# Deeper software pipelining of the attention sums phase: longer look-ahead, four-slot one-hot and value tiles, and re-aliased scratch

A Trainium2 kernel in raw Bass, reviewed for correctness before it was run.

## The reference

~~~python
import numpy as np
import jax
import jax.numpy as jnp
def _softmax(x, axis=-1):
    return jax.nn.softmax(x, axis=axis)
def _gelu(x):
    return jax.nn.gelu(x, approximate=True)
def _silu(x):
    return jax.nn.silu(x)
def _sigmoid(x):
    return jax.nn.sigmoid(x)
def _layernorm(x, axis=-1, eps=1e-05):
    m = jnp.mean(x, axis=axis, keepdims=True)
    v = jnp.var(x, axis=axis, keepdims=True)
    return (x - m) / jnp.sqrt(v + eps)
def _scatter_add(tgt, idx, src, axis=0):
    return tgt.at[idx].add(src)
def _segment_sum(src, seg, n):
    return jax.ops.segment_sum(src, seg, n)
kernel_name = 'mk_gnn_resnorm_d4_gnn_r32_81050b'
def setup_inputs(seed: int=0):
    np.random.seed(seed)
    _w = jnp.asarray
    def _rec_inputs():
        import jax
        import jax.numpy as jnp
        _gk = jax.random.key(seed)
        x = -0.000202 + 1 * jax.random.normal(jax.random.fold_in(_gk, 1), (3125, 64), jnp.float32)
        src = jax.random.randint(jax.random.fold_in(_gk, 2), (100000,), 0, 3125, jnp.int32)
        dst = jax.random.randint(jax.random.fold_in(_gk, 3), (100000,), 0, 3125, jnp.int32)
        _o = jnp.argsort(dst, stable=True)
        src = src[_o]
        dst = dst[_o]
        edge_attr_32 = 0.000196303 + 1.00016 * jax.random.normal(jax.random.fold_in(_gk, 12), (100000, 32), jnp.float32)
        edge_attr_64 = -8.513e-05 + 0.999844 * jax.random.normal(jax.random.fold_in(_gk, 13), (100000, 64), jnp.float32)
        return (x, src, dst, edge_attr_32, edge_attr_64)
    x, src, dst, edge_attr_32, edge_attr_64 = _rec_inputs()
    def _L0_gnn_setup():
        import jax, jax.numpy as jnp
        import numpy as np
        N, D, E, ED, L = (3125, 64, 25000, 32, 5)
        LN_EPS = 1e-05
        def _leaky(x):
            return jax.nn.leaky_relu(x, negative_slope=0.1)
        key = jax.random.key(seed)
        ks = jax.random.split(key, 16)
        s = 0.05
        return {'x': jax.random.normal(ks[0], (N, D), dtype=jnp.float32), 'edge_index': jax.random.randint(ks[1], (2, E), 0, N, dtype=jnp.int64), 'edge_attr': jax.random.normal(ks[2], (E, ED), dtype=jnp.float32), 'W1': jax.random.normal(ks[3], (L, D, 2 * D), dtype=jnp.float32) * s, 'b1': jnp.zeros((L, 2 * D), dtype=jnp.float32), 'W2': jax.random.normal(ks[4], (L, 2 * D, D), dtype=jnp.float32) * s, 'b2': jnp.zeros((L, D), dtype=jnp.float32), 'We1': jax.random.normal(ks[5], (L, ED, D), dtype=jnp.float32) * s, 'be1': jnp.zeros((L, D), dtype=jnp.float32), 'We2': jax.random.normal(ks[6], (L, D, D), dtype=jnp.float32) * s, 'be2': jnp.zeros((L, D), dtype=jnp.float32), 'res_w': jnp.ones((L,), dtype=jnp.float32), 'dot_scale': jnp.ones((L,), dtype=jnp.float32), 'ln_g': jnp.ones((L, D), dtype=jnp.float32), 'ln_b': jnp.zeros((L, D), dtype=jnp.float32)}
    _L0_gnn_all = _L0_gnn_setup()
    _L0_gnn_in = {k: v for k, v in _L0_gnn_all.items() if k in ('W1', 'b1', 'W2', 'b2', 'We1', 'be1', 'We2', 'be2', 'res_w', 'dot_scale', 'ln_g', 'ln_b')}
    del _L0_gnn_all
    def _L1_gnn_setup():
        import jax, jax.numpy as jnp
        import numpy as np
        N_NODES = 3125
        N_EDGES = 1250000
        D_IN = 64
        D_OUT = 64
        key = jax.random.key(seed)
        k1, k2, k3, k4 = jax.random.split(key, 4)
        features = jax.random.normal(k1, (N_NODES, D_IN), dtype=jnp.float32)
        limit = float(np.sqrt(6.0 / (D_IN + D_OUT)))
        weight = jax.random.uniform(k2, (D_IN, D_OUT), minval=-limit, maxval=limit, dtype=jnp.float32)
        bias = jnp.zeros((D_OUT,), dtype=jnp.float32)
        src = jax.random.randint(k3, (N_EDGES,), 0, N_NODES, dtype=jnp.int32)
        dst = jax.random.randint(k4, (N_EDGES,), 0, N_NODES, dtype=jnp.int32)
        return {'features': features, 'weight': weight, 'bias': bias, 'src': src, 'dst': dst, 'n_nodes': N_NODES}
    _L1_gnn_all = _L1_gnn_setup()
    _L1_gnn_in = {k: v for k, v in _L1_gnn_all.items() if k in ('weight', 'bias')}
    del _L1_gnn_all
    def _L2_gnn_setup():
        import jax, jax.numpy as jnp
        import numpy as np
        N, E, D, H, C = (50000, 25000, 64, 2, 64)
        def _transformer_conv(x, src, dst, wq, bq, wk, bk, wv, bv, ws, bs):
            n = x.shape[0]
            q = (x @ wq + bq).reshape(n, H, C)
            k = (x @ wk + bk).reshape(n, H, C)
            v = (x @ wv + bv).reshape(n, H, C)
            qi = q[dst]
            kj = k[src]
            vj = v[src]
            alpha = jnp.einsum('ehc,ehc->eh', qi, kj) / jnp.sqrt(jnp.asarray(C, x.dtype))
            amax = jax.ops.segment_max(alpha, dst, num_segments=n)
            amax = jnp.where(jnp.isfinite(amax), amax, 0.0)
            ex = jnp.exp(alpha - amax[dst])
            denom = jax.ops.segment_sum(ex, dst, num_segments=n)
            a = ex / (denom[dst] + 1e-16)
            out = jax.ops.segment_sum(a[:, :, None] * vj, dst, num_segments=n)
            out = out.mean(axis=1)
            return out + x @ ws + bs
        key = jax.random.key(seed)
        ks = jax.random.split(key, 20)
        x = jax.random.normal(ks[0], (N, D), dtype=jnp.float32)
        edge_index = jax.random.randint(ks[1], (2, E), 0, N, dtype=jnp.int64)
        s = 1.0 / np.sqrt(D)
        def lin(k, din, dout):
            return jax.random.uniform(k, (din, dout), jnp.float32, -s, s)
        inp = {'x': x, 'edge_index': edge_index}
        i = 2
        for l, din in ((1, D), (2, C)):
            for nm, dout in (('wq', H * C), ('wk', H * C), ('wv', H * C), ('ws', C)):
                inp[f'l{l}_{nm}'] = lin(ks[i], din, dout)
                i += 1
                inp[f"l{l}_{nm.replace('w', 'b')}"] = jnp.zeros((dout,), jnp.float32)
        return inp
    _L2_gnn_all = _L2_gnn_setup()
    _L2_gnn_in = {k: v for k, v in _L2_gnn_all.items() if k in ('l1_wq', 'l1_bq', 'l1_wk', 'l1_bk', 'l1_wv', 'l1_bv', 'l1_ws', 'l1_bs', 'l2_wq', 'l2_bq', 'l2_wk', 'l2_bk', 'l2_wv', 'l2_bv', 'l2_ws', 'l2_bs')}
    del _L2_gnn_all
    def _L3_gnn_setup():
        import jax, jax.numpy as jnp
        import numpy as np
        N_NODES = 3125
        N_EDGES = 40000
        D_FEAT = 64
        EPS = 0.0
        key = jax.random.key(seed)
        k1, k2, k3, k4 = jax.random.split(key, 4)
        return {'node_inputs': jax.random.normal(k1, (N_NODES, D_FEAT), dtype=jnp.float32), 'edge_inputs': jax.random.normal(k2, (N_EDGES, D_FEAT), dtype=jnp.float32), 'src': jax.random.randint(k3, (N_EDGES,), 0, N_NODES, dtype=jnp.int32), 'dst': jax.random.randint(k4, (N_EDGES,), 0, N_NODES, dtype=jnp.int32)}
    _L3_gnn_all = _L3_gnn_setup()
    _L3_gnn_in = {k: v for k, v in _L3_gnn_all.items() if k in ()}
    del _L3_gnn_all
    return {'x': x, 'src': src, 'dst': dst, 'edge_attr_32': edge_attr_32, 'edge_attr_64': edge_attr_64, 'L0_gnn_W1': _L0_gnn_in['W1'], 'L0_gnn_b1': _L0_gnn_in['b1'], 'L0_gnn_W2': _L0_gnn_in['W2'], 'L0_gnn_b2': _L0_gnn_in['b2'], 'L0_gnn_We1': _L0_gnn_in['We1'], 'L0_gnn_be1': _L0_gnn_in['be1'], 'L0_gnn_We2': _L0_gnn_in['We2'], 'L0_gnn_be2': _L0_gnn_in['be2'], 'L0_gnn_res_w': _L0_gnn_in['res_w'], 'L0_gnn_dot_scale': _L0_gnn_in['dot_scale'], 'L0_gnn_ln_g': _L0_gnn_in['ln_g'], 'L0_gnn_ln_b': _L0_gnn_in['ln_b'], 'L1_gnn_weight': _L1_gnn_in['weight'], 'L1_gnn_bias': _L1_gnn_in['bias'], 'L2_gnn_l1_wq': _L2_gnn_in['l1_wq'], 'L2_gnn_l1_bq': _L2_gnn_in['l1_bq'], 'L2_gnn_l1_wk': _L2_gnn_in['l1_wk'], 'L2_gnn_l1_bk': _L2_gnn_in['l1_bk'], 'L2_gnn_l1_wv': _L2_gnn_in['l1_wv'], 'L2_gnn_l1_bv': _L2_gnn_in['l1_bv'], 'L2_gnn_l1_ws': _L2_gnn_in['l1_ws'], 'L2_gnn_l1_bs': _L2_gnn_in['l1_bs'], 'L2_gnn_l2_wq': _L2_gnn_in['l2_wq'], 'L2_gnn_l2_bq': _L2_gnn_in['l2_bq'], 'L2_gnn_l2_wk': _L2_gnn_in['l2_wk'], 'L2_gnn_l2_bk': _L2_gnn_in['l2_bk'], 'L2_gnn_l2_wv': _L2_gnn_in['l2_wv'], 'L2_gnn_l2_bv': _L2_gnn_in['l2_bv'], 'L2_gnn_l2_ws': _L2_gnn_in['l2_ws'], 'L2_gnn_l2_bs': _L2_gnn_in['l2_bs']}
def reference(x, src, dst, edge_attr_32, edge_attr_64, L0_gnn_W1, L0_gnn_b1, L0_gnn_W2, L0_gnn_b2, L0_gnn_We1, L0_gnn_be1, L0_gnn_We2, L0_gnn_be2, L0_gnn_res_w, L0_gnn_dot_scale, L0_gnn_ln_g, L0_gnn_ln_b, L1_gnn_weight, L1_gnn_bias, L2_gnn_l1_wq, L2_gnn_l1_bq, L2_gnn_l1_wk, L2_gnn_l1_bk, L2_gnn_l1_wv, L2_gnn_l1_bv, L2_gnn_l1_ws, L2_gnn_l1_bs, L2_gnn_l2_wq, L2_gnn_l2_bq, L2_gnn_l2_wk, L2_gnn_l2_bk, L2_gnn_l2_wv, L2_gnn_l2_bv, L2_gnn_l2_ws, L2_gnn_l2_bs):
    import jax
    import jax.numpy as jnp
    def _L0_gnn_ref(x, edge_index, edge_attr, W1, b1, W2, b2, We1, be1, We2, be2, res_w, dot_scale, ln_g, ln_b):
        import jax, jax.numpy as jnp
        import numpy as np
        N, D, E, ED, L = (3125, 64, 25000, 32, 5)
        LN_EPS = 1e-05
        def _leaky(x):
            return jax.nn.leaky_relu(x, negative_slope=0.1)
        src, dst = (edge_index[0], edge_index[1])
        n = x.shape[0]
        for l in range(W1.shape[0]):
            h = _leaky(x @ W1[l] + b1[l]) @ W2[l] + b2[l]
            e = _leaky(edge_attr @ We1[l] + be1[l]) @ We2[l] + be2[l]
            msg = h[src] * e * dot_scale[l]
            agg = jax.ops.segment_sum(msg, dst, num_segments=n)
            out = x + agg * res_w[l]
            mu = jnp.mean(out, axis=-1, keepdims=True)
            var = jnp.mean(jnp.square(out - mu), axis=-1, keepdims=True)
            x = (out - mu) * jax.lax.rsqrt(var + LN_EPS) * ln_g[l] + ln_b[l]
        return x
    def _L1_gnn_ref(features, weight, bias, src, dst, n_nodes):
        import jax, jax.numpy as jnp
        import numpy as np
        N_NODES = 3125
        N_EDGES = 1250000
        D_IN = 64
        D_OUT = 64
        ones_e = jnp.ones(src.shape[0], dtype=features.dtype)
        deg_out = jnp.maximum(jax.ops.segment_sum(ones_e, src, num_segments=n_nodes), 1.0)
        deg_in = jnp.maximum(jax.ops.segment_sum(ones_e, dst, num_segments=n_nodes), 1.0)
        h = features * (deg_out ** (-0.5))[:, None] @ weight
        rst = jax.ops.segment_sum(h[src], dst, num_segments=n_nodes)
        rst = rst * (deg_in ** (-0.5))[:, None] + bias
        return rst
    def _L2_gnn_ref(x, edge_index, l1_wq, l1_bq, l1_wk, l1_bk, l1_wv, l1_bv, l1_ws, l1_bs, l2_wq, l2_bq, l2_wk, l2_bk, l2_wv, l2_bv, l2_ws, l2_bs):
        import jax, jax.numpy as jnp
        import numpy as np
        N, E, D, H, C = (50000, 25000, 64, 2, 64)
        def _transformer_conv(x, src, dst, wq, bq, wk, bk, wv, bv, ws, bs):
            n = x.shape[0]
            q = (x @ wq + bq).reshape(n, H, C)
            k = (x @ wk + bk).reshape(n, H, C)
            v = (x @ wv + bv).reshape(n, H, C)
            qi = q[dst]
            kj = k[src]
            vj = v[src]
            alpha = jnp.einsum('ehc,ehc->eh', qi, kj) / jnp.sqrt(jnp.asarray(C, x.dtype))
            amax = jax.ops.segment_max(alpha, dst, num_segments=n)
            amax = jnp.where(jnp.isfinite(amax), amax, 0.0)
            ex = jnp.exp(alpha - amax[dst])
            denom = jax.ops.segment_sum(ex, dst, num_segments=n)
            a = ex / (denom[dst] + 1e-16)
            out = jax.ops.segment_sum(a[:, :, None] * vj, dst, num_segments=n)
            out = out.mean(axis=1)
            return out + x @ ws + bs
        src, dst = (edge_index[0], edge_index[1])
        h = _transformer_conv(x, src, dst, l1_wq, l1_bq, l1_wk, l1_bk, l1_wv, l1_bv, l1_ws, l1_bs)
        h = _transformer_conv(h, src, dst, l2_wq, l2_bq, l2_wk, l2_bk, l2_wv, l2_bv, l2_ws, l2_bs)
        return h
    def _L3_gnn_ref(node_inputs, edge_inputs, src, dst):
        import jax, jax.numpy as jnp
        import numpy as np
        N_NODES = 3125
        N_EDGES = 40000
        D_FEAT = 64
        EPS = 0.0
        msgs = jax.nn.relu(node_inputs[src] + edge_inputs)
        agg = jax.ops.segment_sum(msgs, dst, num_segments=node_inputs.shape[0])
        return (1.0 + EPS) * node_inputs + agg
    edge_index = jnp.stack([src, dst])
    x = _layernorm(x + _L0_gnn_ref(x, edge_index, edge_attr_32, L0_gnn_W1, L0_gnn_b1, L0_gnn_W2, L0_gnn_b2, L0_gnn_We1, L0_gnn_be1, L0_gnn_We2, L0_gnn_be2, L0_gnn_res_w, L0_gnn_dot_scale, L0_gnn_ln_g, L0_gnn_ln_b), axis=-1)
    x = _layernorm(x + _L1_gnn_ref(x, L1_gnn_weight, L1_gnn_bias, src, dst, 3125), axis=-1)
    x = _layernorm(x + _L2_gnn_ref(x, edge_index, L2_gnn_l1_wq, L2_gnn_l1_bq, L2_gnn_l1_wk, L2_gnn_l1_bk, L2_gnn_l1_wv, L2_gnn_l1_bv, L2_gnn_l1_ws, L2_gnn_l1_bs, L2_gnn_l2_wq, L2_gnn_l2_bq, L2_gnn_l2_wk, L2_gnn_l2_bk, L2_gnn_l2_wv, L2_gnn_l2_bv, L2_gnn_l2_ws, L2_gnn_l2_bs), axis=-1)
    x = _layernorm(x + _L3_gnn_ref(x, edge_attr_64, src, dst), axis=-1)
    return x
_drawn_inputs = setup_inputs
def setup_inputs(seed=0):
    import zlib
    import numpy as np
    out = dict(_drawn_inputs(seed))
    spreads = {'L0_gnn_b1': (0.0, 0.1),
     'L0_gnn_b2': (0.0, 0.1),
     'L0_gnn_be1': (0.0, 0.1),
     'L0_gnn_be2': (0.0, 0.1),
     'L0_gnn_res_w': (1.0, 0.2),
     'L0_gnn_dot_scale': (1.0, 0.2),
     'L0_gnn_ln_g': (1.0, 0.2),
     'L0_gnn_ln_b': (0.0, 0.1),
     'L1_gnn_bias': (0.0, 0.1),
     'L2_gnn_l1_bq': (0.0, 0.8),
     'L2_gnn_l1_bk': (0.0, 0.8),
     'L2_gnn_l1_bv': (0.0, 0.1),
     'L2_gnn_l1_bs': (0.0, 0.1),
     'L2_gnn_l2_bq': (0.0, 0.8),
     'L2_gnn_l2_bk': (0.0, 0.8),
     'L2_gnn_l2_bv': (0.0, 0.1),
     'L2_gnn_l2_bs': (0.0, 0.1)}
    factors = {'edge_attr_32': 2.799,
     'L2_gnn_l1_wq': 8.0,
     'L2_gnn_l1_wk': 7.891,
     'L2_gnn_l2_wq': 8.0,
     'L2_gnn_l2_wk': 8.0}
    for name, (base, spread) in spreads.items():
        noise = np.random.default_rng([zlib.crc32(name.encode()), seed]).standard_normal(out[name].shape)
        drawn = base * np.exp(spread * noise) if base else spread * noise
        out[name] = jnp.asarray(drawn.astype(out[name].dtype))
    for name, factor in factors.items():
        out[name] = (out[name] * factor).astype(out[name].dtype)
    return out
~~~

## The kernel before

This version passed the check below.

Parts that the change does not touch are left out, as marked.

~~~python
from contextlib import ExitStack
import concourse.bass as bass
from concourse import mybir
ALU = mybir.AluOpType
ACT = mybir.ActivationFunctionType
F32 = mybir.dt.float32
BF16 = mybir.dt.bfloat16
I32 = mybir.dt.int32
U32 = mybir.dt.uint32
AX_X = mybir.AxisListType.X
P = 128
N = 3125
D = 64
E = 100000
DA = 32
LAYERS = 5
HEADS = 2
W = -(-N // P)
NP = W * P
TAIL = N - (W - 1) * P
EP = 125
ET = E // EP
GROUP = 2 * P
NG = -(-(E // GROUP + W) // 8) * 8
SLOTS = NG * GROUP
NB = 2 * NG
NI = NG // 2
U = 4
TRIPS = NI // U
UB = 4 * U
ROW = D + DA + 2
SRC_AT, DST_AT = D + DA, D + DA + 1
ST = 10
S_STEPS = ET // ST
IDX = NI + U
LAGS = (-1, 0, 1, 3)
CH = 4
CHUNKS = [(a, min(a + CH, W)) for a in range(0, W, CH)]
NCH = len(CHUNKS)
HC = HEADS * D
AW = HC + HEADS
QKVS = 3 * HC + D
PARTS = 3
PARTS_W = W * HEADS * PARTS
LN_EPS = 1e-5
FAR = -1e30
FILL = 32
BIGW = (NI + 1) * P
class Chain:
    def __init__(self, eng, sem, base=0):
        self.eng, self.sem, self.base, self.n = eng, sem, base, 0
    def __call__(self, ins):
        self.n += 1
        ins.then_inc(self.sem, 1)
        self.eng.wait_ge(self.sem, self.base + self.n)
def graph_kernel(nc, x_in, src_in, dst_in, a32_in, a64_in, w1_in, b1_in, w2_in, b2_in, we1_in, be1_in,
                 we2_in, be2_in, resw_in, dots_in, lng_in, lnb_in, gw_in, gb_in, conv_in, out):
    with ExitStack() as ctx:
        def sb(name, shape, dt=F32):
            return ctx.enter_context(nc.sbuf_tensor(name, shape, dt))
        def sem(name):
            return ctx.enter_context(nc.semaphore(name))
        def dram(name, shape, dt=F32):
            return nc.dram_tensor(name, shape, dt, kind="Internal").ap()
        rows = dram("rows", (SLOTS, ROW))
        htab = dram("htab", (NP, D))
        kvtab = dram("kvtab", (NP, 2 * HC))
        vslot = dram("vslot", (NI, P, 4 * HC))
        dstT = dram("dstT", (NB, P), BF16)
        big = sb("big", [P, BIGW])
# ... lines 71 to 76 left out
        srcidx = sb("srcidx", [P, NB + 4 * U], U32)
        dstl = sb("dstl", [P, NB])
        idx = sb("idx", [P, U, 4], U32)
        g = sb("g", [P, U, 4, D])
        oh = sb("oh", [P, 2, 4, P])
        msg = sb("msg", [P, 2, 4, D])
        eb = sb("eb", [P, 4, D])
        hb = sb("hb", [P, 2, 512])
        hid = sb("hid", [P, 2, 512])
        iota = sb("iota", [P, P])
        iotap = sb("iotap", [P, 1])
        ident = sb("ident", [P, P])
        zero = sb("zero", [P, 512])
        win = sb("win", [1, len(LAGS), NG + 2 * U], I32)
        deg = sb("deg", [P, 2, W])
        st = sb("st", [P, 8, W])
# ... lines 93 to 99 left out
        def carver():
            at = [0]
            def carve(*shape, dt=F32):
# ... lines 103 to 105 left out
                words = n // 2 if dt == BF16 else n
                v = big[:, at[0]:at[0] + words]
                at[0] += words
                assert at[0] <= BIGW
                if dt != F32:
                    v = v.bitcast(dt)
# ... lines 112 to 135 left out
        gacc = carve(NG)
        fill = carve(FILL * ROW)
        stage = carve(2, ST, ROW)
        sidx = carve(2, ST, dt=U32)
        low = [[carve(ST, P, dt=BF16) for _ in range(2)] for _ in range(2)]
        high = [[carve(ST, W + 1, dt=BF16) for _ in range(2)] for _ in range(2)]
        carve = carver()
        q = carve(W, HC)
        skip = carve(W, D)
        acc = carve(W, AW)
        kv = carve(U, 4, 2 * HC)
        ohT = carve(2, 512)
        ohTb = carve(2, 512, dt=BF16)
        far = carve(U, 512)
        prod = carve(8, D)
        al = carve(U, 8)
        alpha = carve(NI * 8)
        alT = carve(2, P)
        pick = carve(8, P)
        dbc = carve(U, 512, dt=BF16)
        gmax = carve(2, 4)
        nmax = carve(W * HEADS)
        rest = carve(W * HEADS)
        parts = carve(PARTS_W, dt=BF16)
        wcat = carve(QKVS)
        bcat = carve(QKVS)
        vbuf = carve(U, 4 * HC)
        vm = carve(2, 4, AW)
        msum = carve(2, 8)
        dif = carve(2, 8)
        den = carve(W, HEADS)
        away = far.rearrange("p (u c) (k m) -> p u (c k) m", u=2, k=4)[:, :, 0:4, :]
        kvs = vbuf.rearrange("p u (c f) -> p (u c) f", c=2).rearrange("p (k w) f -> p k w f", k=2)
        carve = carver()
        a64 = carve(U, 4, D)
        sum3 = carve(2, 4, D)
        rowst = work[:, :, :, :].rearrange("p k w f -> p (k w f)")[:, 0:2 * UB * ROW].rearrange("p (u c r) -> p u c r", u=2, c=UB)
        turned = tab[:, :, :].rearrange("p w f -> p (w f)").bitcast(BF16)
        pacc = ctx.enter_context(nc.psum_tensor("pacc", [P, 2048], F32))
        pA = ctx.enter_context(nc.psum_tensor("pA", [P, 512], F32))
        pB = ctx.enter_context(nc.psum_tensor("pB", [P, 512], F32))
        pC = ctx.enter_context(nc.psum_tensor("pC", [P, 512], F32))
        pD = ctx.enter_context(nc.psum_tensor("pD", [P, 512], F32))
        pT = [pC, pD]
        pAB = [pA, pB]
        pspread = [pacc[:, 0:1024], pacc[:, 1024:2048]]
        ended = sem("ended")
        const_ready = sem("const_ready")
        p_chain = sem("p_chain")
        x_loaded = sem("x_loaded")
        ids_loaded = sem("ids_loaded")
        filled = sem("filled")
        v_chain = sem("v_chain")
        w_chain = sem("w_chain")
        s_chain = sem("s_chain")
        counted = sem("counted")
        crossed = sem("crossed")
        stage_loaded = [sem(f"stage_loaded{r}") for r in range(2)]
        stage_ready = sem("stage_ready")
# ... lines 195 to 260 left out
        PHASES = ["sorted", "unpacked", "L0", "L1", "scores0", "sums0", "conv0", "scores1", "sums1", "conv1"]
# ... lines 262 to 264 left out
        def back(t, r, k):
            return (t, r - k) if r >= k else (t - 1, r - k + U)
        def ahead(t, r, k):
            return (t, r + k) if r + k < U else (t + 1, r + k - U)
        def windows(engine, t, lag):
            _, v = nc.values_load_multi_w_load_instructions(
                win[0:1, LAGS.index(lag), bass.ds(t * (2 * U), 2 * U)], engines=(engine,), min_val=0, max_val=W - 1)
            return lambda r, k: v[2 * r + k]
        PE, DVE = mybir.EngineType.PE, mybir.EngineType.DVE
# ... lines 274 to 282 left out
        WEIGHT_DMAS = 16 + 1
        TURNS = [(a, min(a + P, NB)) for a in range(0, NB, P)]
        SCORES = [LAYERS + 1, LAYERS + 2]
        @block.sync
        def _(sp):
# ... lines 288 to 325 left out
            with sp.Fori(0, LAYERS) as l:
# ... lines 327 to 338 left out
                for k, v in enumerate((resw_in, dots_in)):
                    sp.dma_start(cols[:, 2 + k:3 + k], layer(v).rearrange("(o u) -> o u", u=1).to_broadcast([P, 1])).then_inc(weights, 16)
                for k, v in enumerate((b2_in, be2_in, lng_in, lnb_in)):
                    sp.dma_start(rowb[:, k, :], layer(v).to_broadcast([P, D])).then_inc(weights, 16)
                sp.wait_ge(tab_ready, l * NCH + NCH)
                sp.dma_start(nodes(htab), tab[:, :, :]).then_inc(tab_stored, 16)
# ... lines 345 to 351 left out
            def load_dst(t, r):
                sp.dma_start(dbc[:, r, :], dst_v[bass.ds(t * U + r, 1), :].to_broadcast([P, 512])).then_inc(dbc_loaded[r], 16)
            for n in range(2):
                for k in range(4):
                    w = HC if k < 3 else D
                    sp.dma_start(wcat[0:D, k * HC:k * HC + w], conv[n][2 * k]).then_inc(conv_loaded, 16)
                    sp.dma_start(bcat[:, k * HC:k * HC + w], row_of(conv[n][2 * k + 1], w)).then_inc(conv_loaded, 16)
                for k, (a, b) in enumerate(CHUNKS):
                    sp.wait_ge(kvs_ready, n * NCH + k + 1)
                    sp.dma_start(nodes(kvtab)[:, a:b, :], kvs[:, k % 2, 0:b - a, :]).then_inc(kvs_stored[k % 2], 16)
                def store_v(t, r):
                    sp.wait_ge(gathered[r], (t + SCORES[n] * TRIPS) * 64 + 64)
                    sp.dma_start(vslot[bass.ds(t * U + r, 1)].rearrange("i p (c f) -> (i p) c f", c=4),
                                 kv[:, r, :, HC:2 * HC]).then_inc(v_stored[r], 16)
                for r in range(U):
                    load_dst(0, r)
# ... lines 368 to 407 left out
        def _(pool):
# ... lines 409 to 466 left out
            for n in range(2):
                for k in range(2):
                    pool.wait_ge(kvs_stored[k], 16 * (n + 1) * len(CHUNKS[k::2]))
                def step(t, r, first):
                    pool.wait_ge(idx_ready, t * U + (SCORES[n] * IDX + r + 1))
                    if not first:
# ... lines 473 to 490 left out
        def _(act):
# ... lines 492 to 505 left out
            barrier(act, "unpacked")
            def copy_turned(first):
                for k, (a, b) in enumerate(CHUNKS):
                    act.wait_ge(n_turned, first + (k + 1))
                    act.copy(xT[:, a * P:b * P], pT[k % 2][0:D, 0:(b - a) * P]).then_inc(n_copied, 1)
            with act.Fori(0, LAYERS) as l:
                copy_turned(l * NCH)
                act.wait_ge(weights, l * (16 * WEIGHT_DMAS) + 16 * WEIGHT_DMAS)
                for k, (a, b) in enumerate(CHUNKS):
                    act.wait_ge(n_up, l * NCH + (k + 1))
                    n = (b - a) * P
                    act.activation(hb[:, k % 2, 0:n], pacc[:, (k % 2) * 512:(k % 2) * 512 + n], ACT.Identity, bias=cols[:, 0:1]).then_inc(n_biased, 1)
                with act.Fori(0, TRIPS) as t:
                    for r in range(U):
                        act.wait_ge(e_up, l * (NI + 1) + t * U + (r + 1))
                        act.activation(hb[:, 0, 0:2 * P], pA[:, 0:2 * P], ACT.Identity, bias=cols[:, 1:2]).then_inc(e_biased, 1)
                root(l + 1)
            root(LAYERS + 1)
            barrier(act, "L0")
            copy_turned(LAYERS * NCH)
            root(LAYERS + 2)
            barrier(act, "L1")
            act.wait_ge(const_ready, 2)
            for n in range(2):
                copy_turned((LAYERS + 1 + n) * NCH)
                def far_of(t, r):
                    act.wait_ge(ohT_ready, t * U + (r + 1 + 2 * n * NI))
                    act.activation(far[:, r, :], ohT[:, r % 2, :], ACT.Copy, scale=-FAR, bias=FAR).then_inc(far_ready, 1)
                def step(t, r, last):
                    act.wait_ge(al_ready, t * U + (r + 1 + n * NI))
                    act.copy(alpha[:, bass.ds((t * U + r) * 8, 8)], al[:, r, :])
                    act.wait_ge(al_turned, t * U + (r + 1 + n * NI))
                    act.copy(alT[0:8, r % 2, :], pT[r % 2][0:8, 0:P]).then_inc(al_copied, 1)
                    if not (last and r == U - 1):
                        far_of(*ahead(t, r, 1))
                far_of(0, 0)
                with act.Fori(0, TRIPS - 1) as t:
                    for r in range(U):
                        step(t, r, False)
                for r in range(U):
                    step(TRIPS - 1, r, True)
                barrier(act, f"scores{n}")
                def trip(t, first):
                    for r in range(U):
                        act.wait_ge(dif_ready, t * U + (r + 1 + n * NI))
                        act.activation(vm[:, r % 2, :, HC:AW], dif[:, r % 2, :].rearrange("p (c h) -> p c h", h=HEADS), ACT.Exp, scale=float(D) ** -0.5).then_inc(ex_ready, 1)
                        if not (first and r < 2):
                            act.wait_ge(sums_ready, t * U + (r - 1 + n * NI))
                        for c in range(4):
                            last = act.activation(away[:, r % 2, c, :], iota[:, :], ACT.Abs, scale=-1.0,
                                                  bias=dstl[:, bass.ds((t * U + r) * 4 + c, 1)])
                        last.then_inc(away_ready, 1)
                        act.wait_ge(away_ready, t * U + (r + 1 + n * NI))
                        act.activation(oh[:, r % 2, :, :], away[:, r % 2, :, :], ACT.Relu, scale=-1.0, bias=1.0).then_inc(hot_ready, 1)
                trip(0, True)
                with act.Fori(1, TRIPS) as t:
                    trip(t, False)
                barrier(act, f"sums{n}")
                if n == 1:
                    root(LAYERS + 3)
                barrier(act, f"conv{n}")
            with act.Fori(0, TRIPS) as t:
                for r in range(U):
                    act.wait_ge(sum_ready, t * U + (r + 1))
                    act.activation(msg[:, r % 2, :, :], sum3[:, r % 2, :, :], ACT.Relu).then_inc(msg_ready, 1)
            root(LAYERS + 4)
        @block.tensor
        def _(pe):
            pe.wait_ge(const_ready, 1)
            pe.wait_ge(counted, 1)
            pe.matmul(pA[:, 0:W], tri[0:EP, :], cnt[0:EP, :], start=True, stop=True)
            pe.matmul(pB[:, 0:W], ones[0:EP, :], cnt[0:EP, :], start=True, stop=True).then_inc(crossed, 1)
            for k in range(2):
                pe.matmul(pT[k][:, 0:W], zero[:, 0:P], zero[:, 0:W], start=True, stop=False, skip_group_check=True)
            with pe.Fori(0, S_STEPS // 2) as t:
                for r in range(2):
                    pe.wait_ge(stage_ready, t * 2 + (r + 1))
                    for k in range(2):
                        for c in range(ST):
                            last = pe.matmul(pT[k][:, 0:W], low[r][k][0:EP, c, :], high[r][k][0:EP, c, 0:W],
                                             start=False, stop=False, skip_group_check=True)
                    last.then_inc(degree_used, 1)
            barrier(pe, "sorted")
            with pe.Fori(0, TRIPS // 2) as t:
# ... lines 590 to 596 left out
            for k, (a, b) in enumerate(TURNS):
                if k >= 2:
                    pe.wait_ge(dst_copied, k - 1)
                pe.transpose(pT[k % 2][0:b - a, 0:P], dstl[:, a:b], ident[:, :]).then_inc(dst_turned, 1)
            pe.drain().then_inc(scattered, 2)
            barrier(pe, "unpacked")
            def turn(src, first):
                for k, (a, b) in enumerate(CHUNKS):
                    if k >= 2:
                        pe.wait_ge(n_copied, first + (k - 1))
                    hold(pe)
                    for w in range(a, b):
                        last = pe.transpose(pT[k % 2][0:D, (w - a) * P:(w - a + 1) * P], src[:, w, :], ident[:, :])
                    last.then_inc(n_turned, 1)
            def open_sums():
                for b in range(4):
                    pe.matmul(pacc[:, b * 512:(b + 1) * 512], zero[:, 0:P], zero[:, :], start=True, stop=False, skip_group_check=True)
            def scatter(at, r, rows_of):
                for k in range(2):
                    w = at(k)
                    for b in range(2):
                        c = 2 * k + b
                        last = pe.matmul(pacc[:, bass.ds(w * D, D)], oh[:, r % 2, c, :], rows_of(r, c),
                                         start=False, stop=False, skip_group_check=True)
                last.then_inc(scattered, 1)
            def up(i):
# ... lines 623 to 625 left out
            with pe.Fori(0, LAYERS) as l:
# ... lines 627 to 643 left out
                def message(r, c):
                    return msg[:, r % 2, c, :]
                def trip(t, first):
                    w = windows(PE, t, 1)
                    for r in range(U):
# ... lines 649 to 677 left out
            with pe.Fori(0, TRIPS) as t:
                w = windows(PE, t, 0)
                for r in range(U):
                    pe.wait_ge(gathered[r], t * 64 + (LAYERS * TRIPS * 64 + 64))
                    pe.wait_ge(msg_ready, t * U + (LAYERS * NI + r + 1))
                    scatter(lambda k: w(r, k), r, lambda r, c: g[:, r, c, :])
            pe.drain().then_inc(summed, 1)
            barrier(pe, "L1")
            pe.wait_ge(const_ready, 2)
            for n in range(2):
                turn((x, x0)[n], (LAYERS + 1 + n) * NCH)
                pe.wait_ge(conv_loaded, 128 * (n + 1))
                for k, (a, b) in enumerate(CHUNKS):
                    pe.wait_ge(n_copied, (LAYERS + 1 + n) * NCH + k + 1)
                    for w in range(a, b):
                        if w >= 2:
                            pe.wait_ge(c_used, n * W + w - 1)
                        pe.matmul(pAB[w % 2][:, 0:QKVS], xT[:, w * P:(w + 1) * P], wcat[0:D, :], start=True, stop=True).then_inc(c_down, 1)
                pe.wait_ge(c_used, (n + 1) * W)
                def spread(t, r, first):
                    at = t * U + (r + n * NI)
                    pe.wait_ge(al_copied, at + 1)
                    if not (first and r < 2):
                        pe.wait_ge(max_taken, at - 1)
                    for c in range(4):
                        for h in range(HEADS):
                            col = ((c // 2) * 4 + h * 2 + c % 2) * P
                            last = pe.matmul(pspread[r % 2][:, col:col + P], pick[:, 2 * c + h, :], alT[:, r % 2, :], start=True, stop=True)
                    last.then_inc(al_spread, 1)
                def step(t, r, at, first):
                    pe.wait_ge(ohT_ready, t * U + (r + 1 + 2 * n * NI))
                    for k in range(2):
                        w = at(r, k)
                        for b in range(2):
                            c = 2 * k + b
                            last = pe.matmul(pAB[r % 2][:, c * P:(c + 1) * P],
                                             ohT[:, r % 2, c * P:(c + 1) * P], flat(q)[:, bass.ds(w * HC, HC)], start=True, stop=True)
                    last.then_inc(q_ready, 1)
                    if not (first and r == 0):
                        spread(*back(t, r, 1), first)
                    pe.wait_ge(al_ready, t * U + (r + 1 + n * NI))
                    pe.transpose(pT[r % 2][0:8, 0:P], al[:, r, :], ident[:, :]).then_inc(al_turned, 1)
                w = windows(PE, 0, 0)
                for r in range(U):
                    step(0, r, w, True)
                with pe.Fori(1, TRIPS) as t:
                    w = windows(PE, t, 0)
                    for r in range(U):
                        step(t, r, w, False)
                spread(TRIPS - 1, U - 1, False)
                barrier(pe, f"scores{n}")
                def maxima(t, r, at):
                    pe.wait_ge(ohT_ready, t * U + (r + 1 + (2 * n + 1) * NI))
                    for k in range(2):
                        w = at(k)
                        for b in range(2):
                            c = 2 * k + b
                            m = HEADS * PARTS
                            last = pe.matmul(pT[r % 2][:, c * m:(c + 1) * m], ohTb[:, r % 2, c * P:(c + 1) * P],
                                             parts[:, bass.ds(w * m, m)], start=True, stop=True)
                    last.then_inc(m_ready, 1)
                def step(t, r, at, last_trip):
                    if not (last_trip and r == U - 1):
                        maxima(*ahead(t, r, 1), lambda k: at(r, k))
                    pe.wait_ge(vm_ready, t * U + (r + 1 + n * NI))
                    pe.wait_ge(hot_ready, t * U + (r + 1 + n * NI))
                    for c in range(4):
                        last = pe.matmul(pAB[r % 2][:, (c // 2) * AW:(c // 2 + 1) * AW], oh[:, r % 2, c, :],
                                         vm[:, r % 2, c, :], start=(c % 2 == 0), stop=(c % 2 == 1))
                    last.then_inc(sums_ready, 1)
                pe.wait_ge(parts_ready, n + 1)
                w = windows(PE, 0, 0)
                maxima(0, 0, lambda k: w(0, k))
                with pe.Fori(0, TRIPS - 1) as t:
                    w = windows(PE, t, -1)
                    for r in range(U):
                        step(t, r, w, False)
                w = windows(PE, TRIPS - 1, -1)
                for r in range(U):
                    step(TRIPS - 1, r, w, True)
                barrier(pe, f"sums{n}")
                barrier(pe, f"conv{n}")
            open_sums()
            with pe.Fori(0, TRIPS) as t:
                w = windows(PE, t, 0)
                for r in range(U):
                    pe.wait_ge(msg_ready, t * U + ((LAYERS + 1) * NI + r + 1))
                    scatter(lambda k: w(r, k), r, lambda r, c: msg[:, r % 2, c, :])
            pe.drain().then_inc(summed, 1)
        @block.vector
        def _(dve):
            chain = Chain(dve, v_chain)
            def over(v, n):
                return v.unsqueeze(2).to_broadcast([v.shape[0], v.shape[1], n])
            def each(v, n):
                return v.unsqueeze(1).to_broadcast([v.shape[0], n, v.shape[1]])
            dve.wait_ge(const_ready, 1)
            dve.wait_ge(ids_loaded, 32)
            for k, ids in enumerate((src_i, dst_i)):
                chain(dve.tensor_scalar(tmp_i[0:EP, :], ids[0:EP, :], P - 1, None, ALU.bitwise_and))
                chain(dve.tensor_copy(key[0:EP, 2 * k, :], tmp_i[0:EP, :]))
                chain(dve.tensor_scalar(tmp_i[0:EP, :], ids[0:EP, :], P.bit_length() - 1, None, ALU.logical_shift_right))
                chain(dve.tensor_copy(key[0:EP, 2 * k + 1, :], tmp_i[0:EP, :]))
            dve.memset(zrow, 0.0)
            chain(dve.memset(gacc, 0.0))
# ... lines 783 to 787 left out
            dve.wait_ge(crossed, 1)
            chain(dve.tensor_scalar(grp[:, 0, :], pB[:, 0:W], float(GROUP - 1), None, ALU.add))
            chain(dve.tensor_copy(grp_i, grp[:, 0, :]))
            chain(dve.tensor_scalar(grp_i, grp_i, GROUP.bit_length() - 1, None, ALU.logical_shift_right))
            chain(dve.tensor_copy(grp[:, 0, :], grp_i))
            chain(dve.tensor_tensor_scan(grp[:, 1, :], grp[:, 0, :], zrow[:, 0:W], 0.0, ALU.add, ALU.add))
            chain(dve.tensor_tensor(grp[:, 2, :], grp[:, 1, :], grp[:, 0, :], ALU.subtract))
            chain(dve.scalar_tensor_tensor(base, grp[:, 2, :], float(GROUP), pA[:, 0:W], ALU.mult, ALU.add))
            chain(dve.tensor_scalar(base, base, -1.0, None, ALU.add))
            with dve.Fori(0, W) as w:
# ... lines 798 to 803 left out
            chain(dve.tensor_copy(slot[0:EP, :], slotf[0:EP, :]))
            chain(dve.tensor_scalar(gacc, gacc, float(W - 1), None, ALU.min))
            chain(dve.memset(win[0:1, :, :], 0))
            for k, lag in enumerate(LAGS):
                a = max(0, -2 * lag)
                chain(dve.tensor_copy(win[0:1, k, a + 2 * lag:NG + 2 * lag], gacc[0:1, a:NG]))
            stage_i = stage.bitcast(I32)
            def stage_step(t, r, first):
                i = t * 2 + r
                if not first:
                    dve.wait_ge(rows_sent[r], t * (16 * ST))
                    dve.wait_ge(degree_used, t * 2 + (r - 1))
# ... lines 816 to 836 left out
            rowst_u = rowst.bitcast(U32)
            def take_apart(t, r, first):
                dve.wait_ge(row_loaded[r], t * 16 + 16)
                if not first:
                    dve.wait_ge(row_turned, t * 2 + (r - 1))
                dve.tensor_copy(hb[:, r, :].rearrange("p (c f) -> p c f", c=UB), rowst[:, r, :, D:D + DA])
                dve.tensor_copy(srcidx[:, bass.ds((t * 2 + r) * UB, UB)], rowst_u[:, r, :, SRC_AT])
                dve.tensor_copy(dstl[:, bass.ds((t * 2 + r) * UB, UB)], rowst[:, r, :, DST_AT]).then_inc(row_split, 1)
            for r in range(2):
                take_apart(0, r, True)
# ... lines 847 to 873 left out
            END = 11
# ... lines 875 to 934 left out
            for n in range(2):
# ... lines 936 to 940 left out
                for k, (a, b) in enumerate(CHUNKS):
                    if k >= 2:
                        dve.wait_ge(kvs_stored[k % 2], 16 * (n * len(CHUNKS[k % 2::2]) + k // 2))
                    for w in range(a, b):
# ... lines 945 to 948 left out
                        if w == b - 1:
                            last.then_inc(kvs_ready, 1)
                        dve.tensor_tensor(skip[:, w, :], ps[:, 3 * HC:QKVS], bcat[:, 3 * HC:QKVS], ALU.add).then_inc(c_used, 1)
                def turned_hot(to, t, r, nth):
                    dve.wait_ge(dbc_loaded[r], t * 16 + (16 + nth * TRIPS * 16))
                    dve.tensor_scalar(to[:, r % 2, :], dbc[:, r, :], iotap[:, 0:1], None, ALU.is_equal).then_inc(ohT_ready, 1)
                def maximum(t, r):
                    at = t * U + (r + n * NI)
                    dve.wait_ge(al_spread, at + 1)
                    dve.wait_ge(far_ready, at + 1)
                    hold(dve)
                    for kh in range(4):
# ... lines 961 to 964 left out
                def keep_max(t, r, k, w):
                    at = t * U + (r + n * NI)
                    own = nmax[:, bass.ds(w * HEADS, HEADS)]
                    dve.wait_ge(max_taken, at + 1)
                    if not (isinstance(at, int) and at + k == 0):
                        dve.wait_ge(n_chain, at * 2 + k)
                    dve.tensor_tensor(own, own, gmax[:, r % 2, 2 * k:2 * k + 2], ALU.max).then_inc(n_chain, 1)
                def score(t, r, w, first, last):
                    at = t * U + (r + 1 + n * NI)
                    dve.wait_ge(gathered[r], t * 64 + (64 + SCORES[n] * TRIPS * 64))
                    dve.wait_ge(q_ready, at)
                    dve.tensor_tensor(prod.rearrange("p (c h) f -> p c (h f)", h=HEADS),
                                      pAB[r % 2][:, :].rearrange("p (c f) -> p c f", c=4),
                                      kv[:, r, :, 0:HC], ALU.mult).then_inc(e_chain, 1)
                    if not (first and r < 3):
                        keep_max(*back(t, r, 3), 0, w(r, 0))
                    dve.wait_ge(e_chain, at + LAYERS * NI)
                    dve.tensor_reduce(al[:, r, :], prod, AX_X, ALU.add).then_inc(al_ready, 1)
                    copy_idx(t * U + (r + U), r)
                    if not (first and r < 3):
                        keep_max(*back(t, r, 3), 1, w(r, 1))
                    if not (last and r == U - 1):
                        if not (first and r == 0):
                            dve.wait_ge(far_ready, at - 1)
                        turned_hot(ohT, *ahead(t, r, 1), 2 * n)
                    if not (first and r < 2):
                        maximum(*back(t, r, 2))
                turned_hot(ohT, 0, 0, 2 * n)
                w = windows(DVE, 0, 3)
                for r in range(U):
                    score(0, r, w, True, False)
                with dve.Fori(1, TRIPS - 1) as t:
                    w = windows(DVE, t, 3)
                    for r in range(U):
                        score(t, r, w, False, False)
                w = windows(DVE, TRIPS - 1, 3)
                for r in range(U):
                    score(TRIPS - 1, r, w, False, r == U - 1)
                w = windows(DVE, TRIPS, 3)
                for r in range(3):
                    for k in range(2):
                        keep_max(TRIPS - 1, r + 1, k, w(r, k))
                    if r < 2:
                        maximum(TRIPS - 1, r + 2)
                dve.wait_ge(n_chain, (n + 1) * NI * 2)
                pv = parts.rearrange("p (m j) -> p m j", j=PARTS)
                chain(dve.tensor_copy(pv[:, :, 0], nmax))
                chain(dve.tensor_tensor(rest, nmax, pv[:, :, 0], ALU.subtract))
                chain(dve.tensor_copy(pv[:, :, 1], rest))
                chain(dve.tensor_tensor(pv[:, :, 2], rest, pv[:, :, 1], ALU.subtract))
                dve.drain().then_inc(parts_ready, 1)
                barrier(dve, f"scores{n}")
                def add_sums(t, r, k, w):
                    at = t * U + (r + n * NI)
                    own = flat(acc)[:, bass.ds(w * AW, AW)]
                    dve.wait_ge(sums_ready, at + 1)
                    if not (isinstance(at, int) and at + k == 0):
                        dve.wait_ge(b_chain, at * 2 + k)
                    dve.tensor_tensor(own, own, pAB[r % 2][:, k * AW:(k + 1) * AW], ALU.add).then_inc(b_chain, 1)
                def add_parts(t, r):
                    dve.wait_ge(m_ready, t * U + (r + 1 + n * NI))
                    dve.tensor_reduce(msum[:, r % 2, :], pT[r % 2][:, 0:8 * PARTS].rearrange("p (m j) -> p m j", j=PARTS),
                                      AX_X, ALU.add).then_inc(m_added, 1)
                def differ(t, r):
                    dve.wait_ge(m_added, t * U + (r + 1 + n * NI))
                    dve.tensor_tensor(dif[:, r % 2, :], alpha[:, bass.ds((t * U + r) * 8, 8)], msum[:, r % 2, :],
                                      ALU.subtract).then_inc(dif_ready, 1)
                def weigh(t, r, w, first, last):
                    dve.wait_ge(ex_ready, t * U + (r + 1 + n * NI))
                    dve.wait_ge(v_loaded[r], t * 16 + (16 + n * TRIPS * 16))
                    dve.tensor_tensor(vm[:, r % 2, :, 0:HC].rearrange("p c (h f) -> p c h f", h=HEADS),
                                      vbuf[:, r, :].rearrange("p (c h f) -> p c h f", c=4, h=HEADS),
                                      vm[:, r % 2, :, HC:AW].unsqueeze(3).to_broadcast([P, 4, HEADS, D]),
                                      ALU.mult).then_inc(vm_ready, 1)
                    if not (last and r == U - 1):
                        add_parts(*ahead(t, r, 1))
                    if not (first and r == 0):
                        add_sums(*back(t, r, 1), 0, w(r, 0))
                    if not (last and r == U - 1):
                        differ(*ahead(t, r, 1))
                    if not (first and r == 0):
                        add_sums(*back(t, r, 1), 1, w(r, 1))
                    if not (last and r >= U - 2):
                        turned_hot(ohTb, *ahead(t, r, 2), 2 * n + 1)
                turned_hot(ohTb, 0, 0, 2 * n + 1)
                turned_hot(ohTb, 0, 1, 2 * n + 1)
                add_parts(0, 0)
                differ(0, 0)
                w = windows(DVE, 0, 1)
                for r in range(U):
                    weigh(0, r, w, True, False)
                with dve.Fori(1, TRIPS - 1) as t:
                    w = windows(DVE, t, 1)
                    for r in range(U):
                        weigh(t, r, w, False, False)
                w = windows(DVE, TRIPS - 1, 1)
                for r in range(U):
                    weigh(TRIPS - 1, r, w, False, True)
                w = windows(DVE, TRIPS, 1)
                for k in range(2):
                    add_sums(TRIPS - 1, U - 1, k, w(0, k))
                barrier(dve, f"sums{n}")
                chain(dve.tensor_scalar(den, acc[:, :, HC:AW], 1e-16, None, ALU.add))
                chain(dve.reciprocal(den, den))
                chain(dve.tensor_scalar(den, den, 1.0 / HEADS, None, ALU.mult))
                chain(dve.tensor_tensor(t1, acc[:, :, 0:D], over(den[:, :, 0], D), ALU.mult))
                chain(dve.tensor_tensor(t2, acc[:, :, D:HC], over(den[:, :, 1], D), ALU.mult))
                chain(dve.tensor_tensor(t1, t1, t2, ALU.add))
                if n == 0:
                    chain(dve.tensor_tensor(x0[:, :, :], t1, skip, ALU.add))
                else:
                    chain(dve.tensor_tensor(t1, t1, skip, ALU.add))
                    chain(dve.tensor_tensor(t1, t1, x[:, :, :], ALU.add))
                    norm(chain, x, False, LAYERS + 3)
                barrier(dve, f"conv{n}")
            for r in range(U):
# ... lines 1081 to 1091 left out
            chain(dve.tensor_tensor(t1, t1, x[:, :, :], ALU.add))
            norm(chain, x, False, LAYERS + 4)
            dve.drain().then_inc(final_ready, 1)
_CONV = [f"L2_gnn_l{l}_{a}{b}" for l in (1, 2) for b in "qkvs" for a in "wb"]
_INS = ["x", "src", "dst", "edge_attr_32", "edge_attr_64"] + [
    f"L0_gnn_{k}" for k in ("W1", "b1", "W2", "b2", "We1", "be1", "We2", "be2", "res_w", "dot_scale", "ln_g", "ln_b")
] + ["L1_gnn_weight", "L1_gnn_bias"] + _CONV
def kernel(**inputs):
    import numpy as np
    import concourse.bacc as bacc
    from concourse.bass_utils import run_bass_kernel_spmd
    nc = bacc.Bacc("TRN2", target_bir_lowering=False, num_devices=1)
    arrays, args = {}, []
    for name in _INS:
        a = np.ascontiguousarray(inputs[name])
        arrays[f"in_{name}"] = a
        args.append(nc.dram_tensor(f"in_{name}", a.shape, mybir.dt.from_np(a.dtype), kind="ExternalInput").ap())
    out = nc.dram_tensor("out_0", (N, D), F32, kind="ExternalOutput").ap()
# ... lines 1110 to 1114 left out
~~~

## The change

The change runs the attention sums phase further ahead. ScalarE prepares distances three items early and one-hot matrices two items early. TensorE and VectorE bring the gathered maxima, their totals and the exponent arguments two items early. To hold the extra items, `vm` grows to four slots, the one-hots move into the four slots of `far`, the distances move into `ohT`, and the window table's lag of -1 becomes -2. ScalarE's work then no longer sits between the exponent and the matmul of the same item.

~~~diff
--- before.py
+++ after.py
@@ -32,9 +32,9 @@
 SRC_AT, DST_AT = D + DA, D + DA + 1
 ST = 10
 S_STEPS = ET // ST
 IDX = NI + U
-LAGS = (-1, 0, 1, 3)
+LAGS = (-2, 0, 1, 3)
 CH = 4
 CHUNKS = [(a, min(a + CH, W)) for a in range(0, W, CH)]
 NCH = len(CHUNKS)
 HC = HEADS * D
@@ -159,13 +159,14 @@
         parts = carve(PARTS_W, dt=BF16)
         wcat = carve(QKVS)
         bcat = carve(QKVS)
         vbuf = carve(U, 4 * HC)
-        vm = carve(2, 4, AW)
+        vm = carve(U, 4, AW)
         msum = carve(2, 8)
         dif = carve(2, 8)
         den = carve(W, HEADS)
-        away = far.rearrange("p (u c) (k m) -> p u (c k) m", u=2, k=4)[:, :, 0:4, :]
+        hot = far.rearrange("p u (k m) -> p u k m", k=4)
+        away = ohT.rearrange("p u (k m) -> p u k m", k=4)
         kvs = vbuf.rearrange("p u (c f) -> p (u c) f", c=2).rearrange("p (k w) f -> p k w f", k=2)
         carve = carver()
         a64 = carve(U, 4, D)
         sum3 = carve(2, 4, D)
@@ -544,23 +545,38 @@
                         step(t, r, False)
                 for r in range(U):
                     step(TRIPS - 1, r, True)
                 barrier(act, f"scores{n}")
-                def trip(t, first):
-                    for r in range(U):
-                        act.wait_ge(dif_ready, t * U + (r + 1 + n * NI))
-                        act.activation(vm[:, r % 2, :, HC:AW], dif[:, r % 2, :].rearrange("p (c h) -> p c h", h=HEADS), ACT.Exp, scale=float(D) ** -0.5).then_inc(ex_ready, 1)
-                        if not (first and r < 2):
-                            act.wait_ge(sums_ready, t * U + (r - 1 + n * NI))
-                        for c in range(4):
-                            last = act.activation(away[:, r % 2, c, :], iota[:, :], ACT.Abs, scale=-1.0,
-                                                  bias=dstl[:, bass.ds((t * U + r) * 4 + c, 1)])
-                        last.then_inc(away_ready, 1)
-                        act.wait_ge(away_ready, t * U + (r + 1 + n * NI))
-                        act.activation(oh[:, r % 2, :, :], away[:, r % 2, :, :], ACT.Relu, scale=-1.0, bias=1.0).then_inc(hot_ready, 1)
-                trip(0, True)
-                with act.Fori(1, TRIPS) as t:
-                    trip(t, False)
+                def away_of(t, r):
+                    for c in range(4):
+                        last = act.activation(away[:, r % 2, c, :], iota[:, :], ACT.Abs, scale=-1.0,
+                                              bias=dstl[:, bass.ds((t * U + r) * 4 + c, 1)])
+                    last.then_inc(away_ready, 1)
+                def hot_of(t, r):
+                    act.wait_ge(away_ready, t * U + (r + 1 + n * NI))
+                    act.activation(hot[:, r, :, :], away[:, r % 2, :, :], ACT.Relu, scale=-1.0, bias=1.0).then_inc(hot_ready, 1)
+                def step(t, r, first, last):
+                    act.wait_ge(dif_ready, t * U + (r + 1 + n * NI))
+                    act.activation(vm[:, r, :, HC:AW], dif[:, r % 2, :].rearrange("p (c h) -> p c h", h=HEADS),
+                                   ACT.Exp, scale=float(D) ** -0.5).then_inc(ex_ready, 1)
+                    if not (last and r >= U - 3):
+                        away_of(*ahead(t, r, 3))
+                    if not (first and r < 2):
+                        act.wait_ge(sums_ready, t * U + (r - 1 + n * NI))
+                    if not (last and r >= U - 2):
+                        hot_of(*ahead(t, r, 2))
+                away_of(0, 0)
+                away_of(0, 1)
+                hot_of(0, 0)
+                away_of(0, 2)
+                hot_of(0, 1)
+                for r in range(U):
+                    step(0, r, True, False)
+                with act.Fori(1, TRIPS - 1) as t:
+                    for r in range(U):
+                        step(t, r, False, False)
+                for r in range(U):
+                    step(TRIPS - 1, r, False, True)
                 barrier(act, f"sums{n}")
                 if n == 1:
                     root(LAYERS + 3)
                 barrier(act, f"conv{n}")
@@ -736,24 +752,25 @@
                             last = pe.matmul(pT[r % 2][:, c * m:(c + 1) * m], ohTb[:, r % 2, c * P:(c + 1) * P],
                                              parts[:, bass.ds(w * m, m)], start=True, stop=True)
                     last.then_inc(m_ready, 1)
                 def step(t, r, at, last_trip):
-                    if not (last_trip and r == U - 1):
-                        maxima(*ahead(t, r, 1), lambda k: at(r, k))
+                    if not (last_trip and r >= U - 2):
+                        maxima(*ahead(t, r, 2), lambda k: at(r, k))
                     pe.wait_ge(vm_ready, t * U + (r + 1 + n * NI))
                     pe.wait_ge(hot_ready, t * U + (r + 1 + n * NI))
                     for c in range(4):
-                        last = pe.matmul(pAB[r % 2][:, (c // 2) * AW:(c // 2 + 1) * AW], oh[:, r % 2, c, :],
-                                         vm[:, r % 2, c, :], start=(c % 2 == 0), stop=(c % 2 == 1))
+                        last = pe.matmul(pAB[r % 2][:, (c // 2) * AW:(c // 2 + 1) * AW], hot[:, r, c, :],
+                                         vm[:, r, c, :], start=(c % 2 == 0), stop=(c % 2 == 1))
                     last.then_inc(sums_ready, 1)
                 pe.wait_ge(parts_ready, n + 1)
                 w = windows(PE, 0, 0)
-                maxima(0, 0, lambda k: w(0, k))
+                for r in range(2):
+                    maxima(0, r, lambda k: w(r, k))
                 with pe.Fori(0, TRIPS - 1) as t:
-                    w = windows(PE, t, -1)
+                    w = windows(PE, t, -2)
                     for r in range(U):
                         step(t, r, w, False)
-                w = windows(PE, TRIPS - 1, -1)
+                w = windows(PE, TRIPS - 1, -2)
                 for r in range(U):
                     step(TRIPS - 1, r, w, True)
                 barrier(pe, f"sums{n}")
                 barrier(pe, f"conv{n}")
@@ -1031,26 +1048,28 @@
                                       ALU.subtract).then_inc(dif_ready, 1)
                 def weigh(t, r, w, first, last):
                     dve.wait_ge(ex_ready, t * U + (r + 1 + n * NI))
                     dve.wait_ge(v_loaded[r], t * 16 + (16 + n * TRIPS * 16))
-                    dve.tensor_tensor(vm[:, r % 2, :, 0:HC].rearrange("p c (h f) -> p c h f", h=HEADS),
+                    dve.tensor_tensor(vm[:, r, :, 0:HC].rearrange("p c (h f) -> p c h f", h=HEADS),
                                       vbuf[:, r, :].rearrange("p (c h f) -> p c h f", c=4, h=HEADS),
-                                      vm[:, r % 2, :, HC:AW].unsqueeze(3).to_broadcast([P, 4, HEADS, D]),
+                                      vm[:, r, :, HC:AW].unsqueeze(3).to_broadcast([P, 4, HEADS, D]),
                                       ALU.mult).then_inc(vm_ready, 1)
-                    if not (last and r == U - 1):
-                        add_parts(*ahead(t, r, 1))
+                    if not (last and r >= U - 2):
+                        add_parts(*ahead(t, r, 2))
                     if not (first and r == 0):
                         add_sums(*back(t, r, 1), 0, w(r, 0))
-                    if not (last and r == U - 1):
-                        differ(*ahead(t, r, 1))
+                    if not (last and r >= U - 2):
+                        differ(*ahead(t, r, 2))
                     if not (first and r == 0):
                         add_sums(*back(t, r, 1), 1, w(r, 1))
-                    if not (last and r >= U - 2):
-                        turned_hot(ohTb, *ahead(t, r, 2), 2 * n + 1)
+                    if not (last and r >= U - 3):
+                        turned_hot(ohTb, *ahead(t, r, 3), 2 * n + 1)
                 turned_hot(ohTb, 0, 0, 2 * n + 1)
                 turned_hot(ohTb, 0, 1, 2 * n + 1)
-                add_parts(0, 0)
-                differ(0, 0)
+                for r in range(2):
+                    add_parts(0, r)
+                    differ(0, r)
+                turned_hot(ohTb, 0, 2, 2 * n + 1)
                 w = windows(DVE, 0, 1)
                 for r in range(U):
                     weigh(0, r, w, True, False)
                 with dve.Fori(1, TRIPS - 1) as t:
~~~

## The check

The check is the build for the chip, then a run in the instruction-level simulator with its race detector on. The run must end, and the outputs must be finite and agree with the reference within bounds. The ways it can end:

A. it passes
B. a data race: two accesses to the same memory (SBUF, PSUM or DRAM) that nothing orders, a PSUM bank conflict among them
C. a semaphore race: a wait that different increments can meet, or an increment or clear that is not ordered with a wait and can change what the wait sees
D. deadlock or hang: instructions wait on each other for ever, whether the build finds the cycle, the simulator stops, or the run times out
E. NaN or inf turns up in an output or on the way
F. wrong values: finite, but they differ from the reference by more than the check allows
G. a read of memory that was never written or still holds another tile's data, or an access out of bounds
H. the build refuses the kernel: no space, an operand or instruction that the hardware rules do not allow, or a check of the builder such as low-precision accumulation
I. the chip stops the program with an error

## The review, before the run

Let i = 4t + r, with NI = 208 and TRIPS = 52.

**Space.** The carve holding `vm` ended at 24,491 words and now ends at 25,531. `BIGW` is 209·128 = 26,752, so it fits.

**Window lag.** For lag -2, a = 4, so `win[j] = gacc[j + 4]`. Step i then reads the windows of item i+2. The zeroed last four entries belong to skipped calls. No visible call still asks for lag -1.

**Counts per n.**
- `away_ready`: 3 in the prologue, then i+3 while `r < U - 3` in the last trip; 208 in total.
- `hot_ready`, `m_ready` and `dif_ready`: 2 in the prologue, then i+2; 208 each.
- `ohT_ready`: 3, then i+3; 208.

The `n*NI` offsets stay right.

**`vm`.** `exp(i)` overwrites the slot of item i-4. It waits for `dif_ready` of i, issued in weigh(i-2) after `add_sums` of i-3 waited for `sums_ready`. The matmul of i-4 is finished. Safe.

**`hot` (in `far`).** Step i writes item i+2 over item i-2, after `act.wait_ge(sums_ready, t * U + (r - 1 + n * NI))`, which means sums(i-2) is complete. In the next round, `far_of` follows barriers that VectorE passes only after the last sums. Safe.

**`pT`.** maxima(i+2) overwrites the bank read by add_parts(i). It waits for `ohT_ready` of i+2, and that `turned_hot` follows differ(i+1), which waited on `m_added`. add_parts(i) is therefore complete. VectorE may still read the other `pT`, which is another bank, so the collision described in the Trainium skill's "PSUM — Partial Sum Buffer" does not arise.

**`pAB`.** sums(i) waits for `vm_ready` of i, and both `add_sums` of i-2 precede that multiply in VectorE's queue. This is unchanged.

**`ohTb`.** turned_hot(i+3) overwrites the slot of item i+1. add_parts(i+2), earlier in the same `weigh`, waited for `m_ready >= i+3`. In the prologue, item 2 follows `add_parts(0, 0)`. Safe.

**`msum`, `dif`.** weigh(i) first waits for `ex_ready` of i, so differ(i) and exp(i) are done before their slots are reused for i+2. Safe.

**Deadlock.**
- weigh(i) needs exp(i), which needs differ(i) from weigh(i-2).
- Its m_ready(i+2) needs turned_hot(i+2) from weigh(i-1), and sums(i-1).
- sums(i-1) needs hot(i-1) from ScalarE step i-3.

Every edge points backward. `dbc` for i+3 reuses the slot freed by turned_hot(i-1). The reload code is not shown, but a wait on that consumption, or on vm_ready(i-1), is already met.

**Initialisation and numerics.** All `hot` and `vm` columns are written before `vm_ready` and `hot_ready` release TensorE. The arithmetic is unchanged.

**Least trusted place: `away` in `ohT`.** Other engines use `ohT` only in the scores phase, across barriers. Within the sums phase, `away_of(i+3)` overwrites the slot that `hot_of(i+1)` read on the same engine. The prologue has this at its tightest, `hot_of(0, 0)` followed directly by `away_of(0, 2)`.

The old code covered this reuse indirectly, through the `sums_ready` wait before the Abs instructions. Now that wait comes after them, and ScalarE never waits on `hot_ready`. Only queue order separates the read from the later write.

The read-after-write direction is covered by `act.wait_ge(away_ready, ...)`. For write-after-read, the Trainium skill's "TensorE: Matmul & The Clock Gate" calls ScalarE a strict FIFO, so a later instruction's writes should not overtake an earlier one's reads. The danger measured in "VectorE: DVE Perf Modes" is a same-engine read after a write, not this direction. If the detector demands a semaphore for this case too, the change fails as a data race.

Chances: A 66%, B 24%, C 2%, D 3%, E 1%, F 1%, G 1%, H 2%, I 0%.

Forecast: A

## The result

The version failed with a data race.

~~~text
RaceCondition: Single-core race (core 0)
WRITE(big) without proper synchronization with prior op READ(big) which is Activation instruction #1824, but this WRITE is only synchronized with Activation instructions through #1819.
Prior Instruction I-1690 : ACT Activation wait:S[away_ready]>=1 out=[dt.float32@big_set+13682:[[26752, 128], [1, 512]]] in=[dt.float32@big_set+12146:[[26752, 128], [1, 512]], 1, -1, 0] func=ActivationFunctionType.Relu  update:S[hot_ready]++1
Current Instruction I-1691 : ACT Activation out=[dt.float32@big_set+12146:[[26752, 128], [1, 128]]] in=[dt.float32@iota_set:[[128, 128], [1, 128]], dt.float32@dstl_set+8:[[832, 128], [1, 1]], -1, 0] func=ActivationFunctionType.Abs 
~~~

## The repair

A later version passed the same check. Against the failing version:

~~~diff
--- before.py
+++ after.py
@@ -541,18 +541,20 @@
                         far_of(*ahead(t, r, 1))
                 far_of(0, 0)
                 with act.Fori(0, TRIPS - 1) as t:
                     for r in range(U):
                         step(t, r, False)
                 for r in range(U):
                     step(TRIPS - 1, r, True)
                 barrier(act, f"scores{n}")
                 def away_of(t, r):
+                    if not (isinstance(t, int) and t * U + r < 2):
+                        act.wait_ge(hot_ready, t * U + (r - 1 + n * NI))
                     for c in range(4):
                         last = act.activation(away[:, r % 2, c, :], iota[:, :], ACT.Abs, scale=-1.0,
                                               bias=dstl[:, bass.ds((t * U + r) * 4 + c, 1)])
                     last.then_inc(away_ready, 1)
                 def hot_of(t, r):
                     act.wait_ge(away_ready, t * U + (r + 1 + n * NI))
                     act.activation(hot[:, r, :, :], away[:, r % 2, :, :], ACT.Relu, scale=-1.0, bias=1.0).then_inc(hot_ready, 1)
                 def step(t, r, first, last):
                     act.wait_ge(dif_ready, t * U + (r + 1 + n * NI))
~~~

## Why

The race is on `away`, the two-slot scratch that the change moved into `ohT`. Both accesses are on ScalarE. The later write waits on no semaphore that shows the earlier read has finished.

The prologue issues `away_of(0, 0)`, `away_of(0, 1)`, `hot_of(0, 0)`, `away_of(0, 2)`, `hot_of(0, 1)`. `hot_of(0, 0)` reads slot 0 of `away`, and `away_of(0, 2)` writes slot `2 % 2 = 0`, the same words. The only wait in this stretch is the one in `hot_of`, `act.wait_ge(away_ready, t * U + (r + 1 + n * NI))`, which for item 0 of round 0 asks for 1.

The message fits this pair.

- **The prior read.** I-1690 is a Relu that waits for `away_ready` at 1, reads 512 words at offset 12146 of `big` and increments `hot_ready`. That is `hot_of(0, 0)`. Its output lies at 13682, which is 12146 + 1024 words of `ohT` + 512 words of `ohTb`: the start of `far`.
- **The current write.** I-1691 is an Abs that writes 128 words at 12146 with its bias at `dstl` offset 8. The bias column is `(t * U + r) * 4 + c`, and 8 with `t = 0` gives `r = 2`, `c = 0`. That is the first Abs of `away_of(0, 2)`.
- **The numbers.** `away_ready` at 1 shows that the fourth Abs of item 0 is complete. Four Abs of item 1 follow it, then the Relu. If the fourth Abs is #1819, the Relu is #1824, as printed. So the write is known to follow #1819 but not #1824.

The old code had this ordering by a longer path. Before the Abs of item i (from the third on) it waited for `sums_ready` at i-1, so the sums of item i-2 were done. TensorE had started those only after `hot_ready` covered item i-2. The change puts `away_of(*ahead(t, r, 3))` ahead of the `sums_ready` wait.

Moving it back behind that wait would not suffice. Step i would then know of sums(i-2), while `away_of(i+3)` needs the end of `hot_of(i+1)`. The steady state thus has the same gap as the prologue: `hot_of(i+1)` is issued at step i-1, and step i waits only on `dif_ready` before it overwrites that slot. The tool reported only the first pair; the later ones are read from the code and not run.

The repair adds two lines to `away_of`:

`if not (isinstance(t, int) and t * U + r < 2):`
`act.wait_ge(hot_ready, t * U + (r - 1 + n * NI))`

For item j of round n the wait asks for n·NI + j - 1, which is reached when the hots of items 0 to j-2 of the round are complete. Item j-2 is the last reader of the slot. The guard leaves out items 0 and 1, whose slots no earlier item of the same sums phase has used.

The wait cannot block for ever. In ScalarE's order `hot_of(0, 0)` precedes `away_of(0, 2)`, and `hot_of(i+1)` precedes `away_of(i+3)`.

The wait orders the two accesses by a completion, so it removes the race and does not merely hide it. These two lines are the whole repair. The lag of -2, the four-slot `vm`, the `hot` slots in `far` and the two-item look-ahead stayed as they were, and that version passed.

The evidence does not settle whether the values would have been wrong without the wait.

## On a chip

Nothing shown runs this on a chip, so harm there is open. The review's strict queue order speaks against it, while the Trainium skill's "ScalarE: Activation LUTs" measures back-to-back ACTIVATEs overlapping by about 93 ns, so order of issue alone does not prove the read ended first. Since the Abs begins with the columns that the 512-column Relu read first, corruption looks unlikely; this is an inference, not run.

## The review in hindsight

The review found the exact place and the exact pair, `hot_of(0, 0)` followed by `away_of(0, 2)`. It saw that the `sums_ready` wait had moved behind the Abs and that "ScalarE never waits on `hot_ready`". It even named the outcome: "If the detector demands a semaphore for this case too, the change fails as a data race." It then chose A, with B at 24%.

The step that went wrong is to rest the forecast on "a later instruction's writes should not overtake an earlier one's reads". Queue order was taken to keep the write behind the read, and the forecast took it to satisfy the race detector as well. The detector did not accept it; what the chip does was not shown.

The code gave signs the other way. `hot_of` waits on ScalarE's own `away_ready`, so this kernel does not trust ScalarE's queue order for a read after a write of the same buffer. The passing version ordered the reuse of `away` through `sums_ready`, and the change dropped that path. The review itself closed VectorE's reuse of `msum` by a semaphore path, `ex_ready` after `dif_ready`, and did not ask the same of `away`. A wait lost between two versions, with nothing in its place, should have decided for B.

Its other findings of safety agree with the later pass, which changed nothing else.

## What to carry to other kernels

When a change moves an instruction ahead of a wait, list every buffer that the wait was protecting, including reuse within one engine that was ordered only by way of another engine. For each slot, name the semaphore and count that show every reader of the old contents complete before the next write. This check reported a read followed by a write on one ScalarE queue as a race, so program order alone does not close such a case. Longer look-ahead over a scratch that keeps two slots is where to count first.
